# A change to a kernel

A Trainium2 kernel in raw Bass. Each change is traced through the code before it is run; then its result is given, and at the end why.

## The inputs

The reference program's inputs, by name, type and shape:

~~~text
x: float32 [8, 256, 512]
ctx_2048: float32 [8, 256, 512]
L0_xattn_Wq: float32 [256, 256]
L0_xattn_bq: float32 [256]
L0_xattn_Wk: float32 [256, 256]
L0_xattn_bk: float32 [256]
L0_xattn_Wv: float32 [256, 256]
L0_xattn_bv: float32 [256]
L0_xattn_Wo: float32 [256, 256]
L0_xattn_bo: float32 [256]
L0_ffn_rms_weight: float32 [512]
L0_ffn_router_w: float32 [512, 8]
L0_ffn_w_gate: float32 [8, 512, 256]
L0_ffn_w_up: float32 [8, 512, 256]
L0_ffn_w_down: float32 [8, 256, 512]
L0_ffn_sw_gate: float32 [512, 256]
L0_ffn_sw_up: float32 [512, 256]
L0_ffn_sw_down: float32 [256, 512]
~~~

## The kernel

This version passes the check below. Parts that the changes do not touch are left out, as marked.

~~~python
from contextlib import ExitStack
import concourse.bass as bass
from concourse import mybir
ALU = mybir.AluOpType
ACT = mybir.ActivationFunctionType
BF16 = mybir.dt.bfloat16
F32 = mybir.dt.float32
F32R = mybir.dt.float32r
I32 = mybir.dt.int32
AX_X = mybir.AxisListType.X
P = 128
B, C, T = 8, 256, 512
KCH = 16
SCALE = float(KCH) ** -0.5
HALVES = 2 * B
HH = 8
CT = C // P
TT = T // P
# ... lines 19 to 33 left out
FIRST = 3
NBUF = 4
LN_EPS, RMS_EPS = 1e-5, 1e-6
E, F, D = 8, 256, T
FT, DT = F // P, D // P
NTILE = B * C // P
TOPK = 2
BLOCKS = NTILE * TOPK + E - 1
GT = 4
GROUPS = NTILE // GT
STORED = 8
YCUT = 2
DY = D // YCUT
def xattn_ffn_kernel(nc, x, ctxt, wqkv_t, wo_t, bias_cols, rms_w, router_t, gate_up, down,
                     sh_gate_up, sh_down, *outs):
    x_t = x.rearrange("b (o p) t -> b p o t", p=P)
    c_t = ctxt.rearrange("b (o p) t -> b p o t", p=P)
    parts_dram = nc.dram_tensor("parts_dram", [NBUF, 2, PARTS, P, T], F32, kind="Internal").ap()
    den_dram = nc.dram_tensor("den_dram", [HH, T], F32, kind="Internal").ap()
    rec_dram = nc.dram_tensor("rec_dram", [HH, T], F32, kind="Internal").ap()
    num_dram = nc.dram_tensor("num_dram", [HH // GH, GH, KCH, T], F32, kind="Internal").ap()
    h_rows = nc.dram_tensor("h_rows", [NTILE * P + P, D], F32, kind="Internal").ap()
    out_t = [out[0:NTILE * P, :].rearrange("(n p) t -> n p t", p=P) for out in outs]
    rows_dram = nc.dram_tensor("rows_dram", [NBUF, PARTS, HH * TT, P], F32, kind="Internal").ap()
    with ExitStack() as outer:
        def sem(name):
            return outer.enter_context(nc.semaphore(name))
        def sb(name, shape, dt=F32, stack=outer):
# ... lines 62 to 68 stand in the diff
        rs_a = sb("rs_a", [P, B * CT])
        rs_b = sb("rs_b", [P, B * CT])
        rs_c = sb("rs_c", [P, B * CT])
        with ExitStack() as same_place:
            pv_raw = sb("pv_raw", [P, 2, HH // GH, T], F32, same_place)
        act_parts = sb("act_parts", [P, 2 * HH // GH * T], F32R)
        with ExitStack() as same_place:
            attn = sb("attn", [P, 2, CT, T], F32, same_place)
        attn_low = sb("attn_low", [P, 2, CT, T], F32R)
        recip = sb("recip", [P, T])
        den = sb("den", [P, HH * T // P])
        bo_all = sb("bo_all", [P, CT])
        bias = sb("bias", [P, 4, CT])
        bqk, bo_col, bv_col = bias[:, 0:2, :], bias[:, 2, :], bias[:, 3, :]
        w_o = sb("w_o", [P, CT, C])
        warm = sb("warm", [P, 1])
        with ExitStack() as same_place:
            sh_gu = sb("sh_gu", [P, DT, 2 * F], F32, same_place)
        c_high = sb("c_high", [P, 2, CT, T], F32R)
        with ExitStack() as same_place:
# ... lines 89 to 95 stand in the diff
            rows_or_down = sb("rows_or_down", [P, NTILE * D], F32, same_place)
        stacks = sb("stacks", [P, NTILE * D], F32R)
        with ExitStack() as same_place:
            early = sb("early", [P, NTILE * D], F32, same_place)
        down_high = sb("down_high", [P, NTILE * D], F32R)
        front_ps = outer.enter_context(nc.psum_tensor("front_ps", [P, 3, T], F32))
        tr_ps = front_ps[:, 0:2, :]
        lg_ps = front_ps[:, 2, 0:NTILE * E].rearrange("p (t e) -> p t e", e=E)
        h_all = rows_or_down[:, :].rearrange("p (t d) -> p t d", d=D)
        ht_all = early[:, :].rearrange("p (g a t) -> p g a t", a=DT, t=GT * P)
        h_part = sem("h_part")
        h_ready = sem("h_ready")
        h_stored = sem("h_stored")
        h_turned = sem("h_turned")
        ht_ready = sem("ht_ready")
        lg_ready = sem("lg_ready")
        attn_ctx = ExitStack()
        def asb(name, shape, dt=F32):
            return sb(name, shape, dt, attn_ctx)
        def aps(name, shape, dt=F32):
            return attn_ctx.enter_context(nc.psum_tensor(name, shape, dt))
        STACK = PAIRS * T
        taken = {"early": 0}
        def piece(size):
            low = taken["early"]
            taken["early"] = low + size
            return early[:, low:low + size]
        def stack(name, i):
            if i < 2:
                low = STACK * (i + 2 * (name == "k_stack"))
                return stacks[:, low:low + STACK].rearrange("p (h t) -> p h t", t=T)
            return asb(f"{name}{i}", [P, PAIRS, T], F32R)
        q_stack = [stack("q_stack", i) for i in range(NBUF)]
# ... lines 129 to 135 stand in the diff
        xn_low = down_high[:, 2 * CT * T:3 * CT * T].rearrange("p (o t) -> p o t", t=T)
        qk32 = piece(2 * T).rearrange("p (i t) -> p i t", t=T)
        parts = piece(2 * PARTS * T).bitcast(F32R).rearrange("p (i s t) -> p i s t", i=2, t=T)
        v_t = [piece(TT * HH * 32).rearrange("p (s h k) -> p s h k", s=TT, k=32) for i in range(2)]
        v_t += [asb(f"v_t{i}", [P, TT, HH, 32]) for i in range(2, NBUF)]
        probs = asb("probs", [P, 2, 4, T])
        negmax = asb("negmax", [P, 2, HH * TT])
        nm_parts = asb("nm_parts", [HH * TT, PARTS, P], F32R)
        with ExitStack() as same_place:
            w_t = sb("w_t", [P, 3, CT, C], F32, same_place)
        w_low = asb("w_low", [P, 3, CT, C], F32R)
        w_high = asb("w_high", [P, 3, CT, C], F32R)
        smax_ps = front_ps
        st_ps = aps("st_ps", [P, STBUF, T])
        pv_ps = aps("pv_ps", [P, T])
        proj_ps = aps("proj_ps", [P, T])
        ident_ready = sem("ident_ready")
        v_ones = sem("v_ones")
        w_loaded = sem("w_loaded")
        wv_loaded = sem("wv_loaded")
        wo_loaded = sem("wo_loaded")
        b_loaded = sem("b_loaded")
        c_loaded = [sem(f"c_loaded{i}") for i in range(2)]
        x_loaded = [sem(f"x_loaded{b}") for b in range(B)]
# ... lines 160 to 163 left out
        scale_ready = sem("scale_ready")
# ... lines 165 to 168 left out
        attn_high_ready = sem("attn_high_ready")
        attn_split = sem("attn_split")
# ... lines 171 to 177 left out
        low_ready = sem("low_ready")
# ... lines 179 to 188 left out
        nm_parts_ready = sem("nm_parts_ready")
# ... lines 190 to 196 left out
        zeros_ready = sem("zeros_ready")
        dump_cleared = sem("dump_cleared")
# ... lines 199 to 206 left out
        y_ready = sem("y_ready")
        stats_ready = sem("stats_ready")
        x1_ready = sem("x1_ready")
        FIRST_UNITS = (2, 4, 8, 10)
# ... lines 211 to 221 left out
        def halves_at(pieces, u):
            for i, units in enumerate(pieces):
                if u in units:
                    return i, [j for j, unit in enumerate(units) if unit == u]
# ... lines 226 to 229 left out
        def value_batch(s):
            return s // 2 + 1 if s % 2 == 0 and s // 2 + 1 < B else None
# ... lines 232 to 240 left out
        def turns(n):
            return n + 2
        def values_before(s):
            return 2 * min((s - 1) // 2 + 2, B) if s > 0 else 2
# ... lines 245 to 248 left out
        LAST = CT * (B - 1)
        EARLY = LAST - CT
        count = {"step": 0}
        def out_batch(s):
            return (s - 3) // 2 if s % 2 == 1 and s >= 3 else None
# ... lines 254 to 263 left out
        def den_in(sp, n):
            sp.wait_ge(den_written, 16 * (n + 1))
            sp.dma_start(den[:, :], den_dram.rearrange("h (q r) -> (h q) r", r=HH * T // P)
                         ).then_inc(den_loaded, 16)
        def num_in(sp, n):
            sp.wait_ge(num_written, 16 * GH * (n + 1))
            if n >= 4:
                sp.wait_ge(x1_ready, X1_START + CT * (n // 2 - 1))
            sp.dma_start(attn[:, n // 2 % 2, n % 2, :],
                         num_dram.rearrange("g j k t -> (g j k) t")).then_inc(num_loaded, 16)
        def rec_out(sp, n):
            sp.wait_ge(den_inverted, n + 1)
            sp.wait_ge(attn_ready, ATTN_START + n)
            sp.dma_start(rec_dram.rearrange("h (q r) -> (h q) r", r=HH * T // P), den[:, :]
                         ).then_inc(rec_written, 16)
        def rec_in(sp, n):
            sp.wait_ge(rec_written, 16 * (n + 1))
            sp.dma_start(recip[:, :], rec_dram.rearrange("h (o t) -> h o t", o=1).broadcast_to([HH, KCH, T])
                         ).then_inc(rec_loaded, 16)
        def project_out(pe, b, o, kt, bank):
            if kt == 0 and o == 0:
                pe.wait_ge(attn_ready, ATTN_START + 2 * (b + 1))
                pe.wait_ge(vt_copied, values_before(2 * b + 3))
                pe.wait_ge(nm_parts_ready, turns(min(2 * b + 4, HALVES - 1)))
                pe.wait_ge(qk32_ready, 2 * min(2 * b + 7, HALVES))
            if kt == 0 and (b > 0 or o > 0):
                pe.wait_ge(x1_ready, X1_START + 2 * b + o)
            cols = slice(o * P, (o + 1) * P)
# ... lines 292 to 300 stand in the diff
                mm = nc.tensor.matmul(bank, w_o[:, kt, cols], attn[:, b % 2, kt, :],
                                      start=(kt == 0), stop=(kt == CT - 1))
            if kt == CT - 1:
                mm.then_inc(y_ready, 1)
        def chained(dve, ins):
            count["step"] += 1
            ins.then_inc(dve_step, 1)
            dve.wait_ge(dve_step, count["step"])
        def row_stats(dve, lo, hi):
            for b in range(lo // CT, hi // CT):
                dve.wait_ge(x_loaded[b], 16)
                for t in range(CT * b, CT * (b + 1)):
                    last = nc.vector.bn_stats(stats[:, t, :], x_sb[:, t, :])
            chained(dve, last)
        def row_variance(dve, lo, hi, scale=1.0, eps=LN_EPS):
            for t in range(lo, hi):
                last = nc.vector.bn_aggr(mv[:, t, :], stats[:, t, :])
            chained(dve, last)
            chained(dve, nc.vector.tensor_scalar(rs_a[:, lo:hi], mv[:, lo:hi, 1], scale, eps, ALU.mult, ALU.add))
        def rstd_guess(dve, lo, hi):
            chained(dve, nc.vector.tensor_scalar(rs_b[:, lo:hi].bitcast(I32), rs_a[:, lo:hi].bitcast(I32), 1, None,
                                                 ALU.arith_shift_right))
            chained(dve, nc.vector.tensor_scalar(rs_b[:, lo:hi].bitcast(I32), rs_b[:, lo:hi].bitcast(I32), -1.0, float(0x5F3759DF),
                                                 ALU.mult, ALU.add))
        def rstd_step(dve, lo, hi, i, done=None):
            chained(dve, nc.vector.tensor_tensor(rs_c[:, lo:hi], rs_b[:, lo:hi], rs_b[:, lo:hi], ALU.mult))
            chained(dve, nc.vector.scalar_tensor_tensor(out=rs_c[:, lo:hi], in0=rs_c[:, lo:hi], scalar=-0.5, in1=rs_a[:, lo:hi],
                                                        op0=ALU.mult, op1=ALU.mult))
            last = nc.vector.scalar_tensor_tensor(out=(rs_b if i < NEWTON - 1 else rstd)[:, lo:hi], in0=rs_c[:, lo:hi], scalar=1.5,
                                                  in1=rs_b[:, lo:hi], op0=ALU.add, op1=ALU.mult)
            if done is None:
                chained(dve, last)
            else:
                last.then_inc(done, 1)
        def row_rstd(dve, lo, hi):
            rstd_guess(dve, lo, hi)
            for i in range(NEWTON):
                rstd_step(dve, lo, hi, i)
# ... lines 339 to 346 left out
        def divide(eng, n):
            eng.wait_ge(rec_loaded, 16 * (n + 1))
            eng.wait_ge(num_loaded, 16 * (n + 1))
            half = attn[:, n // 2 % 2, n % 2, :]
            eng.tensor_tensor(half, half, recip[:, :], ALU.mult).then_inc(attn_ready, 1)
        def residual(dve, b, o, bank):
            dve.wait_ge(y_ready, 2 * b + o + 1)
# ... lines 354 to 359 left out
        def make_h(dve, t):
            nc.vector.scalar_tensor_tensor(out=h_all[:, t, :], in0=x_sb[:, t, :], scalar=mv[:, t, 0:1], in1=rms_bc[:, :],
                                           op0=ALU.subtract, op1=ALU.mult).then_inc(h_part, 1)
# ... lines 363 to 379 left out
        def logits(pe, t):
            pe.wait_ge(ht_ready, t + 1)
            for a in range(DT):
                mm = nc.tensor.matmul(lg_ps[:, t, :], ht_all[:, t // GT, a, t % GT * P:(t % GT + 1) * P], w_rt[:, a, :],
# ... lines 384 to 388 left out
        def rows_half_out(eng, g):
            eng.wait_ge(nm_parts_ready, g + 1)
# ... lines 391 to 399 left out
        with nc.Block() as block:
            @block.sync
            def _(sp):
# ... lines 403 to 411 left out
                def write_part(n, i):
                    sp.wait_ge(low_ready, 2 * n + i + 1)
                    sp.dma_start(parts_dram[n % NBUF, i].rearrange("s p t -> p s t"),
                                 parts[:, i, :, :].bitcast(F32)).then_inc(parts_written[i], 16)
                def load_stack(n, i):
# ... lines 417 to 421 left out
                    for tile in range(TILES):
                        low, high = HALFP * tile, PAIRS * T * tile
                        both = rows[:, :, high:high + PAIRS * T].rearrange("s k f -> (s k) f")
                        one = rows[0, :, high:high + PAIRS * T]
# ... lines 426 to 429 left out
                                     ).then_inc(stack_loaded[n % NBUF], 16)
                def rows_out(n):
                    sp.wait_ge(nm_parts_ready, turns(n))
                    sp.dma_start(rows_dram[n % NBUF].rearrange("s r t -> r s t"),
                                 nm_parts[:, :, :].bitcast(F32)).then_inc(rows_written, 16)
                def rows_in(n):
                    sp.wait_ge(rows_written, 16 * turns(n))
                    by_tile = rows_dram[n % NBUF].rearrange("s (g c j) t -> s c g (j t)", g=GROUPS2, c=TILES)
                    for tile in range(TILES):
                        low = HALFP * tile + SROWS
                        sp.dma_start(q_stack[n % NBUF][low:low + PARTS, :, :].rearrange("p (g h) t -> p g (h t)", g=GROUPS2).bitcast(F32),
                                     by_tile[:, tile, :, :]).then_inc(rows_loaded[n % NBUF], 16)
                for n in range(FIRST):
                    for i in range(2):
                        write_part(n, i)
                    for i in range(2):
                        if n < FIRST - 1:
                            load_stack(n, i)
                sp.wait_ge(first_loaded, 16 * TILES)
                rows_half_out(sp, 1)
                load_stack(FIRST - 1, 0)
# ... lines 451 to 458 stand in the diff
                        numerators_out(sp, s - 1)
                        den_in(sp, s - 1)
                        num_in(sp, s - 1)
                    if proj:
                        write_part(s + 3, 0)
                        if not spread(s):
                            load_stack(s + 3, 0)
                            write_part(s + 3, 1)
                    if s + 1 < HALVES:
                        rows_out(s + 1)
                    if proj and spread(s):
                        load_stack(s + 3, 0)
                    if s > 0:
                        rec_out(sp, s - 1)
                    if s + 1 < HALVES:
                        rows_in(s + 1)
                    if proj and spread(s):
                        write_part(s + 3, 1)
                    if s > 0:
                        rec_in(sp, s - 1)
# ... lines 479 to 484 stand in the diff
                        sp.dma_start(sh_dn[:, :, :], sh_down).then_inc(shared_loaded, 16)
            @block.gpsimd
            def _(pool):
                for b in range(2):
                    nc.gpsimd.dma_start(c_sb[:, b, :, :], c_t[b]).then_inc(c_loaded[b], 16)
                nc.gpsimd.memset(ident[:, :], 0.0).then_inc(ident_ready, 1)
                pool.wait_ge(ident_ready, 1)
                nc.gpsimd.affine_select(out=ident[:, :], in_=ident[:, :], compare_op=ALU.not_equal, fill=1.0,
                                        base=0, pattern=[[-1, P]], channel_multiplier=1).then_inc(ident_ready, 1)
                pool.wait_ge(ident_ready, 2)
                nc.gpsimd.memset(probs[0:PARTS, 0, :, :], 1.0).then_inc(ones_set, 1)
                for i in range(2):
                    nc.gpsimd.memset(v_t[i][:, :, :, KCH:32], 1.0).then_inc(v_ones, 1)
                def high(n, i):
                    pool.wait_ge(qk32_ready, 2 * n + i + 1)
                    pool.wait_ge(parts_written[i], 16 * n)
                    nc.gpsimd.tensor_copy(parts[:, i, 0, :], qk32[:, i, :]).then_inc(high_ready, 1)
                def low(n, i):
                    pool.wait_ge(high_ready, 2 * n + i + 1)
                    nc.gpsimd.tensor_tensor(parts[:, i, 1, :], qk32[:, i, :], parts[:, i, 0, :].bitcast(F32),
                                            ALU.subtract).then_inc(low_ready, 1)
                def normalize(b):
                    pool.wait_ge(qk_ready, 4 * b)
                    pool.wait_ge(xn_ready, 2)
                    if b >= 4:
                        pool.wait_ge(scale_ready, 1)
                    for ct in range(CT):
                        t = CT * b + ct
                        last = nc.gpsimd.tensor_scalar(xn[:, ct, :], x_sb[:, t, :], mv[:, t, 0:1], rstd[:, t:t + 1],
                                                       ALU.subtract, ALU.mult)
                    last.then_inc(xn_ready, 1)
                def split_xn(b):
                    pool.wait_ge(xn_ready, b + 1)
                    nc.gpsimd.tensor_copy(xn_high[:, :, :], xn).then_inc(xn_high_ready, 1)
                    pool.wait_ge(xn_high_ready, b - 1)
# ... lines 520 to 530 stand in the diff
                    pool.wait_ge(c_high_ready, b - 1)
                    nc.gpsimd.tensor_tensor(c_low[:, b % 2, :, :], c_sb[:, b % 2, :, :], c_high[:, b % 2, :, :].bitcast(F32),
                                            ALU.subtract).then_inc(c_split, 1)
                def split_w(i, lo, hi):
                    nc.gpsimd.tensor_copy(w_high[:, lo:hi, :, :], w_t[:, lo:hi, :, :]).then_inc(w_high_ready, 1)
                    pool.wait_ge(w_high_ready, i + 1)
                    nc.gpsimd.tensor_tensor(w_low[:, lo:hi, :, :], w_t[:, lo:hi, :, :], w_high[:, lo:hi, :, :].bitcast(F32),
                                            ALU.subtract).then_inc(w_split, 1)
                for n in range(FIRST):
                    for i in range(2):
                        if n == FIRST - 1:
                            high(n, i)
                        low(n, i)
# ... lines 544 to 549 stand in the diff
                        nc.gpsimd.dma_start(c_sb[:, b % 2, :, :], c_t[b]).then_inc(c_loaded[b % 2], 16)
                    if s + 3 < HALVES:
                        for i in range(2):
                            high(s + 3, i)
                            low(s + 3, i)
                    if s % 2 == 0 and b < B:
                        split_c(b)
                        normalize(b)
                        split_xn(b)
                    if s == 0:
                        pool.wait_ge(qk_ready, 2 * (FIRST + 1))
                        split_w(0, 0, 2)
                        pool.wait_ge(v_ready, 2 * 2)
                        split_w(1, 2, 3)
                    if s == 1:
                        pool.wait_ge(wo_loaded, 16)
                        nc.gpsimd.tensor_copy(w_o_high[:, :, :], w_o[:, :, :]).then_inc(wo_high_ready, 1)
# ... lines 567 to 574 stand in the diff
                    if s > 0:
                        divide(pool, s - 1)
                    if s == 1:
                        pool.wait_ge(zeros_ready, 1)
                        nc.gpsimd.dma_start(h_rows[NTILE * P:, :], zeros[:, :]).then_inc(dump_cleared, 16)
                        for i in range(YCUT):
                            nc.gpsimd.dma_start(outs[i][NTILE * P:, :], zeros[:, 0:DY]).then_inc(dump_cleared, 16)
                pool.wait_ge(dump_cleared, 16 * (1 + YCUT))
            @block.scalar
            def _(act):
                def qk_bias(n, i):
# ... lines 586 to 593 stand in the diff
                    act.wait_ge(v_ready, 2 * b + r + 1)
                    if b >= 2:
                        act.wait_ge(pv_done, STEPS * (2 * b - 2))
                    pieces = proj_ps[:, :].rearrange("p (s c h k) -> p s c h k", s=2, c=2, k=KCH)
                    for half in range(2):
                        last = nc.scalar.activation(v_t[(2 * b + half) % NBUF][:, 2 * r:2 * r + 2, :, 0:KCH],
                                                    pieces[:, :, half, :, :], ACT.Copy)
                    last.then_inc(vt_copied, 1)
                act.wait_ge(b_loaded, 16)
                nc.scalar.activation(warm[:, :], bias[:, 0, 0:1], ACT.Exp, scale=0.0).then_inc(warmed, 1)
                act.wait_ge(warmed, 1)
                for n in range(2):
                    qk_bias(n, 0)
                    qk_bias(n, 1)
                v_copy(0, 0)
                v_copy(0, 1)
                act.wait_ge(ones_set, 1)
                for i in range(NBUF):
                    for tile in range(TILES):
                        low = HALFP * tile + SROWS
                        act.dma_start(k_stack[i][low:low + PARTS, :, :].bitcast(F32), probs[0:PARTS, 0, :, :]
                                      ).then_inc(ones_loaded, 16)
# ... lines 616 to 626 left out
                for s in range(HALVES):
                    proj = s + 3 < HALVES
                    for u in range(UNITS):
# ... lines 630 to 639 left out
                        if u == 0 and spread(s - 1) and value_batch(s - 1) is not None:
                            v_copy(value_batch(s - 1), 1)
                        if proj and ended_at(kq_units(s), u) is not None:
                            qk_bias(s + 3, ended_at(kq_units(s), u))
                        if value_batch(s) is not None and ended_at(late_units(s), u) is not None:
# ... lines 645 to 647 left out
            def _(pe):
                pe.wait_ge(zeros_ready, 1)
                for _ in range(4):
                    nc.tensor.matmul(pv_ps[:, :], zeros[:, 0:P], zeros[:, :], start=True, stop=True)
                pe.wait_ge(w_loaded, 16)
                def filler(bank):
                    nc.tensor.matmul(bank, zeros[:, 0:P], zeros[:, 0:bank.shape[-1]], start=True, stop=True)
                def project_qk(n, i, kts=range(CT)):
                    s = n - 3
                    if i == 0 and 0 in kts:
# ... lines 658 to 662 left out
                        if s >= 0:
                            pe.wait_ge(nm_parts_ready, turns(s))
                            pe.wait_ge(vt_copied, values_before(s))
                            pe.wait_ge(x1_ready, X1_START + CT * outputs_before(s))
                    elif 0 in kts:
                        pe.wait_ge(qk32_ready, 2 * n + 1)
                        pe.wait_ge(xn_ready, n // 2 + 1)
                        if spread(s):
                            pe.wait_ge(nm_parts_ready, turns(s + 1))
                    b, cols = n // 2, slice((n % 2) * P, (n % 2) * P + P)
                    if b < 2:
                        src = c_sb[:, b % 2, :, :] if i == 0 else xn
                        for kt in kts:
                            mm = nc.tensor.matmul(proj_ps[:, :], w_t[:, i, kt, cols], src[:, kt, :],
                                                  start=(kt == 0), stop=(kt == CT - 1))
                    else:
# ... lines 679 to 685 left out
                        for kt in kts:
                            for j, (w, src) in enumerate(((w_high, high), (w_high, low), (w_low, high))):
                                mm = nc.tensor.matmul(proj_ps[:, :], w[:, i, kt, cols], src[:, kt, :],
                                                      start=(kt == 0 and j == 0), stop=(kt == CT - 1 and j == PRODUCTS - 1))
                    if CT - 1 in kts:
                        mm.then_inc(qk_ready, 1)
                def project_v(b, r, tiles=(0, 1)):
                    if 0 in tiles:
                        if r == 1:
                            pe.wait_ge(vt_copied, 2 * b + 1)
                        else:
                            pe.wait_ge(qk32_ready, 4 * (b + 1))
                            if b >= 2:
                                pe.wait_ge(nm_parts_ready, turns(2 * b - 1))
                    for i in tiles:
# ... lines 701 to 704 left out
                        for kt in range(CT):
                            if b < 2:
                                mm = nc.tensor.matmul(there, c_sb[:, b % 2, kt, here], w_t[:, 2, kt, :],
                                                      start=(kt == 0), stop=(kt == CT - 1))
                            else:
                                for j, (src, w) in enumerate(((c_high, w_high), (c_high, w_low), (c_low, w_high))):
                                    mm = nc.tensor.matmul(there, src[:, b % 2, kt, here], w[:, 2, kt, :],
                                                          start=(kt == 0 and j == 0), stop=(kt == CT - 1 and j == PRODUCTS - 1))
# ... lines 713 to 726 left out
                def turn_first(g):
                    if g == 0:
                        pe.wait_ge(qk32_ready, 2 * FIRST)
                    else:
                        pe.wait_ge(nm_parts_ready, 1)
# ... lines 732 to 777 left out
                for o in range(CT):
                    for kt in range(CT):
                        mm = nc.tensor.matmul(st_ps[:, 0, o:o + 1], w_o[:, kt, o * P:(o + 1) * P], bv_col[:, kt:kt + 1],
                                              start=(kt == 0), stop=(kt == CT - 1))
# ... lines 782 to 785 left out
                for u in range(0, UNITS, TILES):
                    max_pass(0, u)
                    max_pass(0, u + 1)
                    if u in FIRST_UNITS:
                        i, kt = FIRST_UNITS.index(u) // CT, FIRST_UNITS.index(u) % CT
                        project_qk(2, i, (kt,))
# ... lines 792 to 802 left out
                for s in range(HALVES):
                    for u in range(0, UNITS, TILES):
                        scores(s, u)
                        scores(s, u + 1)
                        while passed < maxima_until(s, u):
                            max_pass(passed // UNITS, passed % UNITS)
                            passed += 1
                        if u % GH == 0 and STEPS * s + u // GH >= 1:
                            pv(STEPS * s + u // GH - 1)
                        i, kts = halves_at(kq_units(s), u)
                        if s + 3 < HALVES and kts:
                            project_qk(s + 3, i, kts)
                        if u == turn_unit(s) and s + 1 < HALVES:
                            turn_max(s + 1)
                        i, parts_here = halves_at(late_units(s), u)
                        if value_batch(s) is not None and parts_here:
                            project_v(value_batch(s), i, parts_here)
                        if out_batch(s) is not None:
                            for kt in parts_here:
                                project_out(pe, out_batch(s), i, kt, proj_ps[:, :])
                        if s == 0 and u == 0:
                            filler(pv_ps[:, :])
                        if s == 1 and u in (18, 22, 26, 30):
                            pe.wait_ge(nm_parts_ready, turns(s + 1))
# ... lines 827 to 832 stand in the diff
                        e = early_step(s, u)
                        if e == 0:
                            pe.wait_ge(front_loaded, 16 * 2)
                        if e is not None and 1 <= e <= EARLY:
                            turn_h(pe, e - 1)
                        if e is not None and 2 <= e <= EARLY + 1:
                            logits(pe, e - 2)
                pv(STEPS * HALVES - 1)
            @block.vector
            def _(dve):
                def normalize(b):
                    if b > 0:
                        dve.wait_ge(qk_ready, 4 * b)
                    for ct in range(CT):
                        t = CT * b + ct
                        last = nc.vector.tensor_scalar(xn[:, ct, :], x_sb[:, t, :], mv[:, t, 0:1], rstd[:, t:t + 1],
                                                       ALU.subtract, ALU.mult)
                    last.then_inc(xn_ready, 1)
                def high(n, i):
                    dve.wait_ge(qk32_ready, 2 * n + i + 1)
                    if n > 0:
                        dve.wait_ge(parts_written[i], 16 * n)
                    nc.vector.tensor_copy(parts[:, i, 0, :], qk32[:, i, :]).then_inc(high_ready, 1)
                def maxima(n, u):
                    dve.wait_ge(s_ready, UNITS * n + u + 1)
                    if u == 0 and n >= 2:
                        dve.wait_ge(nm_turned, turns(n - 2))
# ... lines 860 to 863 left out
                def max_parts(i, units):
# ... lines 865 to 869 left out
                    nc.vector.tensor_tensor(nm_parts[0:units, 1, :], proj_ps[0:units, 0:P], nm_parts[0:units, 0, :].bitcast(F32),
                                            ALU.subtract).then_inc(nm_parts_ready, 1)
                nc.vector.memset(zeros[:, :], 0.0).then_inc(zeros_ready, 1)
# ... lines 873 to 886 left out
                for u in range(UNITS):
                    maxima(0, u)
                    if u == 1:
                        dve.wait_ge(bo_ready, 1)
                        nc.vector.tensor_tensor(bo_all[:, :], bo_col[:, :], st_ps[:, 0, 0:CT], ALU.add).then_inc(x1_ready, X1_START)
                    if u == HALF_UNITS + 5:
                        max_parts(0, HALF_UNITS)
                for u in range(AHEAD):
                    maxima(1, u)
                    if u == 1:
                        max_parts(1, HALF_UNITS)
                def row_stats_of(b, o):
                    t = CT * b + o
                    dve.wait_ge(x1_ready, X1_START + t + 1)
                    nc.vector.bn_stats(stats[:, t, :], x_sb[:, t, :]).then_inc(stats_ready, 1)
                found = UNITS + AHEAD
                for s in range(HALVES):
                    for u in range(0, UNITS, TILES):
                        while found < maxima_until(s, u):
                            maxima(found // UNITS, found % UNITS)
                            found += 1
# ... lines 908 to 919 stand in the diff
                            residual(dve, out_batch(s - 1), 1, proj_ps[:, :])
                            row_stats_of(out_batch(s - 1), 1)
                        if u == parts_unit(s) and s + 1 < HALVES:
                            max_parts(s + 2, UNITS)
                        if out_batch(s) is not None and ended_at(late_units(s), u) is not None:
                            residual(dve, out_batch(s), ended_at(late_units(s), u), proj_ps[:, :])
                            row_stats_of(out_batch(s), ended_at(late_units(s), u))
                        if s == HALVES - 2 and u == 0:
                            dve.wait_ge(stats_ready, EARLY)
                            dve.wait_ge(xn_ready, B)
                            token_variance(dve, 0, EARLY)
                        if s == HALVES - 2 and u == 2:
                            rstd_guess(dve, 0, EARLY)
                        if s == HALVES - 2 and u in (4, 6, 8):
                            rstd_step(dve, 0, EARLY, (u - 4) // 2)
                        e = early_step(s, u)
                        if e == 0:
                            dve.wait_ge(front_loaded, 16 * 2)
                            dve.wait_ge(st_ready, UNITS * (HALVES - 2))
                            dve.wait_ge(pv_done, STEPS * (HALVES - 2))
                            dve.wait_ge(qk_ready, 2 * HALVES)
                            dve.wait_ge(v_ready, 2 * B)
                            dve.wait_ge(low_ready, 2 * HALVES)
                            for i in range(2):
                                dve.wait_ge(parts_written[i], 16 * HALVES)
                        if e is not None and e < EARLY:
                            make_h(dve, e)
                        if e is not None and 1 <= e <= EARLY:
# ... lines 948 to 950 left out
        token_ctx = ExitStack()
        def tsb(name, shape, dt=F32):
            return sb(name, shape, dt, token_ctx)
# ... lines 954 to 958 left out
        w_dn_high = down_high[:, :].rearrange("p (e a d) -> p e a d", e=E, a=FT)
        silu_g = attn[:, 0, :, :]
        sh_act = pv_raw
        act_gu = zeros[:, 0:F]
# ... lines 963 to 966 left out
        h_t = attn[:, 1, :, :].rearrange("p r (a t) -> p r a t", a=DT)
# ... lines 968 to 989 left out
        free = rows_or_down[:, KEPT * FT * D:].bitcast(BF16)
# ... lines 991 to 994 left out
        before = tsb("before", [P, P], BF16)
        ones_bf = tsb("ones_bf", [P, P], BF16)
        cnt_all = tps("cnt_all", [P, D])
# ... lines 998 to 1033 left out
        y_added = [sem(f"y_added{i}") for i in range(YCUT)]
# ... lines 1035 to 1037 left out
        with nc.Block() as block:
            @block.sync
            def _(sp):
# ... lines 1041 to 1051 left out
                def store_base(t):
                    sp.wait_ge(shared_added, t + 1)
                    for i in range(YCUT):
# ... lines 1055 to 1063 left out
                sp.wait_ge(base_first, 16 * YCUT * 2 * RING)
                sp.wait_ge(base_rest, 16 * YCUT * (NTILE - 2 * RING))
            @block.gpsimd
            def _(pool):
# ... lines 1068 to 1083 left out
                pool.wait_ge(base_first, 16 * YCUT * 2 * RING)
                for k in range(RING):
                    gather(k)
                pool.wait_ge(dump_cleared, 16 * (1 + YCUT))
                pool.wait_ge(base_rest, 16 * YCUT * (NTILE - 2 * RING))
                for k in range(BLOCKS):
                    pool.wait_ge(y_copied, k + 1)
                    for i in range(YCUT):
# ... lines 1092 to 1098 left out
                for i in range(YCUT):
                    pool.wait_ge(y_added[i], 16 * BLOCKS)
            @block.scalar
            def _(act):
# ... lines 1103 to 1130 left out
                def y_copy(k):
                    act.wait_ge(dn_ready, k + 1)
                    if k >= RING:
                        for i in range(YCUT):
# ... lines 1135 to 1138 left out
                act.wait_ge(base_first, 16 * YCUT * 2 * RING)
# ... lines 1140 to 1153 left out
            def _(pe):
# ... lines 1155 to 1177 left out
                def out_last(o):
                    pe.wait_ge(ht_ready, EARLY + 1 + o)
                    for kt in range(CT):
                        project_out(pe, B - 1, o, kt, tr_ps[:, o, :])
# ... lines 1182 to 1233 left out
                def down(k, expert):
# ... lines 1235 to 1239 left out
                    for a in range(FT):
                        for i, (act, w) in enumerate(((act_high, w_dn_high), (act_high, w_dn_low), (act_low, w_dn_high))):
# ... lines 1242 to 1279 left out
            def _(dve):
# ... lines 1281 to 1306 left out
                for o in range(CT):
                    residual(dve, B - 1, o, tr_ps[:, o, :])
# ... lines 1309 to 1316 left out
                def by_expert(ap):
                    return ap.rearrange("p (t o) -> p t o", o=1).broadcast_to([P, NTILE, E])
                def by_tile(ap):
                    return ap.rearrange("p (o e) -> p o e", o=1).broadcast_to([P, NTILE, E])
# ... lines 1321 to 1335 left out
                V.tensor_tensor(small[:, 2, :], small[:, 1, :], small[:, 0, :], ALU.subtract).then_inc(gap_ready, 1)
# ... lines 1337 to 1339 left out
                for s in (1, 2, 4, 8):
                    V.tensor_copy(dst[:, 0:s, :], src[:, 0:s, :])
                    chained(dve, V.tensor_tensor(dst[:, s:NTILE, :], src[:, s:NTILE, :], src[:, 0:NTILE - s, :], ALU.add))
                    src, dst = dst, (PB if dst is PA else PA)
# ... lines 1344 to 1346 left out
                chained(dve, V.tensor_tensor(blk[:, 0:NTILE, :],
                                             total.rearrange("p (o e) -> p o e", o=1).broadcast_to([P, NTILE, E]),
                                             blk_e[:, 0:NTILE].rearrange("p (t o) -> p t o", o=1).broadcast_to([P, NTILE, E]),
# ... lines 1350 to 1354 left out
                for s in (1, 2, 4):
                    V.tensor_copy(dst[:, 0:s], src[:, 0:s])
                    chained(dve, V.tensor_tensor(dst[:, s:E], src[:, s:E], src[:, 0:E - s], ALU.add))
                    src, dst = dst, (spare if dst is na else na)
                ends, first = src, dst
                chained(dve, V.tensor_tensor(first, ends, nb, ALU.subtract))
                chained(dve, V.tensor_scalar(first, first, float(P), None, ALU.mult))
                chained(dve, V.tensor_tensor(POS, run, TOT, ALU.subtract))
                chained(dve, V.tensor_tensor(POS, POS, by_tile(first), ALU.add))
                chained(dve, V.tensor_tensor(POS, POS, cnt_ps[:, 0, :, :], ALU.add))
                for c, m in enumerate((M1, M2)):
                    chained(dve, V.tensor_tensor(LG, m, POS, ALU.mult))
                    chained(dve, V.tensor_reduce(small[:, 8 + c, :], LG, AX_X, ALU.add))
                def by_slot(ap, n):
                    return ap.rearrange("p (s o) -> p s o", o=1).broadcast_to([P, SLOTS, n])
# ... lines 1370 to 1374 left out
                for c in range(TOPK):
                    done = V.tensor_tensor(slot_i[:, 3, c * NTILE:(c + 1) * NTILE], ids_i[:, 0:NTILE],
                                           slot_i[:, 2, c * NTILE:(c + 1) * NTILE], ALU.subtract)
# ... lines 1378 to 1388 left out
                chained(dve, V.tensor_tensor(wf[:, 1, :], wf[:, 0, :], vals[:, :, 2], ALU.subtract))
                chained(dve, V.tensor_copy(vals[:, :, 3], wf[:, 1, :]))
                chained(dve, V.tensor_tensor(vals[:, :, 4], wf[:, 1, :], vals[:, :, 3], ALU.subtract))
                dve.wait_ge(h_stored, 16 * NTILE)
                dve.wait_ge(h_turned, NTILE)
                chained(dve, V.tensor_tensor(is_block, iota_bf[:, 0:BLOCKS].rearrange("p (o k) -> p o k", o=1).broadcast_to([P, SLOTS, BLOCKS]),
# ... lines 1395 to 1402 left out
                V.tensor_tensor(in_part, iota_bf[:, :].rearrange("p (o q) -> p o q", o=1).broadcast_to([P, SLOTS, P]),
                                by_slot(place[:, 0, :], P), ALU.is_equal).then_inc(places_ready, 1)
                chained(dve, V.tensor_tensor(blk[:, 0:BLOCKS, 0:E - 1],
                                             iota[:, 0:BLOCKS].rearrange("p (t o) -> p t o", o=1).broadcast_to([P, BLOCKS, E - 1]),
                                             ends[:, 0:E - 1].rearrange("p (o e) -> p o e", o=1).broadcast_to([P, BLOCKS, E - 1]),
# ... lines 1408 to 1421 left out
                def split_down(e):
                    dve.wait_ge(wdn_high, e + 1)
                    V.tensor_tensor(w_dn_low[:, e, :, :], w_dn[:, e, :, :], w_dn_high[:, e, :, :].bitcast(F32),
                                    ALU.subtract).then_inc(wdn_low, 1)
# ... lines 1426 to 1428 left out
                def turn_copy(k):
# ... lines 1430 to 1434 left out
                    V.tensor_tensor(act_low, at_ps[:, :, :], act_high.bitcast(F32), ALU.subtract).then_inc(actT_ready, 1)
# ... lines 1436 to 1444 left out
def kernel(**inputs):
# ... lines 1446 to 1448 left out
    def turned(w):
        return np.asarray(w).T.reshape(CT, P, C).transpose(1, 0, 2)
# ... lines 1451 to 1453 left out
    def column(b):
        return np.asarray(b).reshape(CT, P).T
# ... lines 1456 to 1467 left out
    laid["rms_w"] = inputs["L0_ffn_rms_weight"]
    laid["router_t"] = by_row(inputs["L0_ffn_router_w"])
# ... lines 1470 to 1479 left out
    for i in range(YCUT):
        args.append(nc.dram_tensor(f"out_{i}", (B * C + P, DY), F32, kind="ExternalOutput").ap())
    xattn_ffn_kernel(nc, *args)
    r = run_bass_kernel_spmd(nc, [arrays], core_ids=[0])
    return np.concatenate([r.results[0][f"out_{i}"][:B * C] for i in range(YCUT)], axis=-1).reshape(B, C, T)
~~~

## The check

Each version is built for the chip and then run in the instruction-level simulator with its race detector on. The run must end, and the outputs must be finite and agree with the reference within bounds. A version can fail by a data race, a semaphore race, a deadlock, NaN or inf, wrong values, a read of memory that it has not written, or a refusal by the build. The simulator fills memory that was never written with NaN and refuses most reads of bytes that still belong to an earlier tile.

## Change 1, to the kernel above

~~~diff
--- before.py
+++ after.py
@@ -62,7 +62,9 @@
             return stack.enter_context(nc.sbuf_tensor(name, shape, dt))
         x_sb = sb("x_sb", [P, B * CT, T])
         ident = sb("ident", [P, P])
-        zeros = sb("zeros", [P, D])
+        with ExitStack() as same_place:
+            zeros = sb("zeros", [P, D], F32, same_place)
+        attn_high = [sb("attn_high0", [P, T], F32R)]
         stats = sb("stats", [P, B * CT, 6])
         mv = sb("mv", [P, B * CT, 2])
         rstd = sb("rstd", [P, B * CT])
@@ -89,7 +91,9 @@
             sh_dn = sb("sh_dn", [P, FT, D], F32, same_place)
         xn_high = sb("xn_high", [P, CT, T], F32R)
         w_rt = sb("w_rt", [P, DT, E])
-        rms_bc = sb("rms_bc", [P, D])
+        with ExitStack() as same_place:
+            rms_bc = sb("rms_bc", [P, D], F32, same_place)
+        attn_high += [sb("attn_high1", [P, T], F32R)]
         front_loaded = sem("front_loaded")
         shared_loaded = sem("shared_loaded")
         with ExitStack() as same_place:
@@ -129,7 +133,6 @@
         k_stack = [stack("k_stack", i) for i in range(NBUF)]
         c_sb = piece(2 * CT * T).rearrange("p (i o t) -> p i o t", i=2, t=T)
         xn = piece(CT * T).rearrange("p (o t) -> p o t", t=T)
-        attn_high = down_high[:, 3 * CT * T:3 * CT * T + 2 * T].rearrange("p (i t) -> p i t", t=T)
         w_o_high = asb("w_o_high", [P, CT, C], F32R)
         w_o_low = asb("w_o_low", [P, CT, C], F32R)
         c_low = down_high[:, 0:2 * CT * T].rearrange("p (i o t) -> p i o t", i=2, t=T)
@@ -292,9 +295,9 @@
             if b < B - 2:
                 if kt == 0 and o == 0:
                     pe.wait_ge(wo_split, 1)
-                    pe.wait_ge(attn_split, b + 1)
-                for j, (w, a) in enumerate(((w_o_high, attn_high[:, kt, :]), (w_o_high, attn_low[:, b % 2, kt, :]),
-                                            (w_o_low, attn_high[:, kt, :]))):
+                    pe.wait_ge(attn_split, CT * (b + 1))
+                for j, (w, a) in enumerate(((w_o_high, attn_high[kt][:, :]), (w_o_high, attn_low[:, b % 2, kt, :]),
+                                            (w_o_low, attn_high[kt][:, :]))):
                     mm = nc.tensor.matmul(bank, w[:, kt, cols], a, start=(kt == 0 and j == 0),
                                           stop=(kt == CT - 1 and j == PRODUCTS - 1))
             else:
@@ -451,8 +454,6 @@
                 rows_half_in(sp, 1, rows_loaded[0])
                 load_stack(FIRST - 1, 1)
                 load_x(4, B)
-                sp.dma_start(rms_bc[:, :], rms_w.rearrange("(o d) -> o d", o=1).broadcast_to([P, D])).then_inc(front_loaded, 16)
-                sp.dma_start(w_rt[:, :, :], router_t).then_inc(front_loaded, 16)
                 for s in range(HALVES):
                     proj = s + 3 < HALVES
                     if s > 0:
@@ -479,6 +480,9 @@
                     if proj:
                         load_stack(s + 3, 1)
                     if s == HALVES - 3:
+                        sp.wait_ge(y_ready, CT * (B - 2))
+                        sp.dma_start(rms_bc[:, :], rms_w.rearrange("(o d) -> o d", o=1).broadcast_to([P, D])).then_inc(front_loaded, 16)
+                        sp.dma_start(w_rt[:, :, :], router_t).then_inc(front_loaded, 16)
                         sp.wait_ge(qk_ready, 2 * HALVES)
                         sp.wait_ge(v_ready, 2 * B)
                         sp.dma_start(sh_gu[:, :, :], sh_gate_up).then_inc(shared_loaded, 16)
@@ -520,11 +524,17 @@
                     nc.gpsimd.tensor_tensor(xn_low, xn, xn_high[:, :, :].bitcast(F32), ALU.subtract).then_inc(xn_split, 1)
                 def split_attn(b):
                     pool.wait_ge(attn_ready, ATTN_START + 2 * (b + 1))
-                    pool.wait_ge(low_ready, 2 * min(2 * b + 7, HALVES))
-                    nc.gpsimd.tensor_copy(attn_high[:, :, :], attn[:, b % 2, :, :]).then_inc(attn_high_ready, 1)
-                    pool.wait_ge(attn_high_ready, b + 1)
-                    nc.gpsimd.tensor_tensor(attn_low[:, b % 2, :, :], attn[:, b % 2, :, :], attn_high[:, :, :].bitcast(F32),
-                                            ALU.subtract).then_inc(attn_split, 1)
+                    if b == 0:
+                        pool.wait_ge(dump_cleared, 16 * (1 + YCUT))
+                        pool.wait_ge(nm_parts_ready, turns(3))
+                    else:
+                        pool.wait_ge(y_ready, CT * b)
+                    for kt in range(CT):
+                        half = attn[:, b % 2, kt, :]
+                        nc.gpsimd.tensor_copy(attn_high[kt][:, :], half).then_inc(attn_high_ready, 1)
+                        pool.wait_ge(attn_high_ready, CT * b + kt + 1)
+                        nc.gpsimd.tensor_tensor(attn_low[:, b % 2, kt, :], half, attn_high[kt][:, :].bitcast(F32),
+                                                ALU.subtract).then_inc(attn_split, 1)
                 def split_c(b):
                     pool.wait_ge(c_loaded[b % 2], 16 * (b // 2 + 1))
                     nc.gpsimd.tensor_copy(c_high[:, b % 2, :, :], c_sb[:, b % 2, :, :]).then_inc(c_high_ready, 1)
@@ -544,6 +554,8 @@
                 for i in range(2, NBUF):
                     nc.gpsimd.memset(v_t[i][:, :, :, KCH:32], 1.0).then_inc(v_ones, 1)
                 for s in range(HALVES):
+                    if out_batch(s) is not None and out_batch(s) < B - 2:
+                        split_attn(out_batch(s))
                     b = (s + 4) // 2
                     if s % 2 == 0 and b < B:
                         pool.wait_ge(v_ready, 2 * (b - 1))
@@ -567,8 +579,9 @@
                         pool.wait_ge(wo_high_ready, 1)
                         nc.gpsimd.tensor_tensor(w_o_low[:, :, :], w_o[:, :, :], w_o_high[:, :, :].bitcast(F32),
                                                 ALU.subtract).then_inc(wo_split, 1)
-                    if out_batch(s) is not None and out_batch(s) < B - 2:
-                        split_attn(out_batch(s))
+                    if s == HALVES - 2:
+                        pool.wait_ge(y_ready, CT * (B - 2))
+                        nc.gpsimd.memset(zeros[:, :], 0.0).then_inc(zeros_ready, 1)
                     if s == HALVES - 1:
                         for t in range(STORED):
                             store_h(pool, t)
@@ -586,8 +599,6 @@
                     act.wait_ge(qk_ready, 2 * n + i + 1)
                     if n > 0:
                         act.wait_ge(low_ready, 2 * n + i - 1)
-                    if i == 0 and n >= FIRST + 1 and out_batch(n - 4) is not None:
-                        act.wait_ge(y_ready, CT * (out_batch(n - 4) + 1))
                     nc.scalar.activation(qk32[:, i, :], proj_ps[:, :], ACT.Identity,
                                          bias=bqk[:, i, n % 2:n % 2 + 1]).then_inc(qk32_ready, 1)
                 def v_copy(b, r):
@@ -827,6 +838,7 @@
                             filler(proj_ps[:, :])
                         if s == HALVES - 2 and u in (2, 6, 10, 14):
                             pe.wait_ge(x1_ready, X1_START + CT * outputs_before(s))
+                            pe.wait_ge(zeros_ready, 2)
                             if u > turn_unit(s):
                                 pe.wait_ge(nm_parts_ready, turns(s + 1))
                             filler(proj_ps[:, :])
@@ -908,12 +920,12 @@
                         if s in (1, 2) and u in (16, 24):
                             t = 4 * CT + 2 * CT * (s - 1) + (u - 16) // 4
                             row_stats(dve, t, t + CT)
-                        if s == 3 and u == 14:
+                        if s == 3 and u == 20:
                             row_variance(dve, 4 * CT, B * CT)
-                        if s == 3 and u == 16:
+                        if s == 3 and u == 22:
                             rstd_guess(dve, 4 * CT, B * CT)
-                        if s == 3 and u in (20, 22, 24):
-                            rstd_step(dve, 4 * CT, B * CT, (u - 20) // 2, scale_ready if u == 24 else None)
+                        if s == 3 and u in (24, 26, 28):
+                            rstd_step(dve, 4 * CT, B * CT, (u - 24) // 2, scale_ready if u == 28 else None)
                         if u == 10 and s > 0:
                             invert(dve, s - 1)
                         if u == 0 and spread(s - 1) and out_batch(s - 1) is not None:
~~~

### Trace

1. The hunks, in order.
- `zeros` moves into a `same_place` stack, followed by the new F32R tensor `attn_high0` [128, 512].
- `rms_bc` likewise, followed by `attn_high1`.
- The view of `attn_high` inside `down_high` is removed.
- `project_out`: the `attn_split` wait becomes `CT * (b + 1)`; the operands become `attn_high[kt][:, :]`.
- SP: the `rms_bc` and `w_rt` loads move to s = 13, behind `y_ready >= 12`.
- `split_attn`: the `low_ready` wait goes; new waits on `dump_cleared`, `nm_parts_ready` and `y_ready`; a copy and a subtract per `kt`.
- The `split_attn` call moves to the top of Pool's trip; a new `memset(zeros)` at s = 14.
- `qk_bias` loses its `y_ready` wait.
- The PE filler at s = 14 waits `zeros_ready >= 2`.
- DVE's rstd chain at s = 3 moves from u = 14..24 to u = 20..28.

2. Layout. `zeros` is freed when its stack closes, so `attn_high0` takes the same bytes; both are 512 × 4 = 2048 bytes a partition. The same holds for `rms_bc` and `attn_high1`. SBUF does not grow. The operands stay F32R in SBUF, read by Pool through `.bitcast(F32)` and by PE as the moving operand with 512 columns into one bank.

3. Counts. CT = 2, B = 8, HALVES = 16. `out_batch(s)` gives b = 0 at s = 3, b = 5 at s = 13 and b = 6 at s = 15. The split runs for b < 6.
- `attn_high_ready` is awaited at 2b + kt + 1: 1, 2 for b = 0 and 11, 12 for b = 5, one increment per copy.
- `attn_split` reaches 2(b + 1) after batch b, which is PE's wait.
- `y_ready` rises once per (b, o), so 2b means batches up to b − 1 are projected, and 12 means batches 0..5 are.

The numbers agree with the waits.

4. Can Pool block at the top of its trip? At s = 3, `split_attn(0)` needs `attn_ready >= ATTN_START + 2`. `divide(pool, 0)` and `divide(pool, 1)` were issued at the ends of trips 1 and 2, so both precede it. `dump_cleared >= 48` comes from the three DMAs of trip 1. `nm_parts_ready >= turns(3) = 5` comes from `max_parts(s + 2, UNITS)` at DVE's s = 2: two early calls give 2, and trips 0, 1, 2 give 3, 4, 5. That needs PE's `turn_max(3)` in trip 2, which needs Pool's work of trip 2 at most. For b = 1 at s = 5, `y_ready >= 2` needs `project_out(0)`. Its wait `qk32_ready >= 14` depends on `low_ready >= 12` from Pool's trip 2 (`low(5, 1)`). It needs nothing from Pool's trip 5. No cycle shows here.

5. Does the first write of `attn_high0` race with readers of `zeros`?
- The three dump DMAs are covered by the full count 48.
- The four warm-up matmuls and the fillers at s = 0 and at s = 1 (u = 18..30) precede `turn_max(3)` of trip 2 in PE order. The Trainium skill, "PSUM — Partial Sum Buffer", states that matmuls start and complete in program order. DVE's `max_parts` reads `proj_ps` after the turn; its wait lines are left out. Pool's wait for 5 then follows all these reads.
- DVE's first `memset(zeros)` is ordered through `zeros_ready >= 1`, which Pool waited for in trip 1.

The suspicion closes on `pool.wait_ge(nm_parts_ready, turns(3))`.

6. Overwrites for b ≥ 1. The copy into `attn_high[kt]` follows PE's reads of batch b − 1 by `pool.wait_ge(y_ready, CT * b)`. It also follows Pool's own subtract of batch b − 1: that subtract raised `attn_split`, PE waited for it, and then raised `y_ready`. `attn_low[:, b % 2]` was last read in batch b − 2 and is covered by the same wait. Within a trip each subtract waits for its copy through `attn_high_ready`.

7. The second `memset(zeros)`. At s = 14 Pool waits `y_ready >= 12`, so every PE read of `attn_high0` is done, and so is the subtract of batch 5. Can 12 be reached? `project_out(5)` runs in PE's trip 13. It needs `split_attn(5)` from Pool's trip 13 and `qk32_ready >= 32`, which needs `low_ready >= 30`, already given by `low(14, 1)` in trip 11. The filler's wait for `zeros_ready >= 2` sits at u = 2 of trip 14, after `x1_ready >= X1_START + CT * outputs_before(14)`. `outputs_before` and `spread` are left out. DVE's spread residual stands at `u == 0`, ahead of u = 2. The fillers then read bytes freshly written under the name `zeros`.

8. Is `zeros_ready` ambiguous? The waits for 1 (PE at its start, Pool in trip 1) are passed before the second increment. Pool issues that increment itself, after `y_ready >= 12`, which PE raises long after its first wait. The value 2 needs both increments.

9. `rms_bc` after `attn_high1`. The load waits `y_ready >= 12` at the end of SP's trip 13, so PE's reads and Pool's last subtract are done. The whole tensor is rewritten under its own name. Readers wait `front_loaded >= 32` at e = 0, which is both DMAs in full. DVE's other waits at e = 0 (`st_ready >= UNITS * 14`) place it in trip 14 or later. Does PE need SP's trip 14 before finishing batch 5? `rows_in(14)` and `load_stack(15, ·)` were issued in trips 13 and 12, before the wait. `early_step` is left out, so the exact u of e = 0 cannot be set against a spread projection.

10. The removed waits. `low_ready` in `split_attn` and `y_ready` in `qk_bias` remain to be accounted for. The old `attn_high` sat at `down_high[3072:4096]`. `early` shares those bytes, and its first pieces are `c_sb` 0:2048, `xn` 2048:3072 and `qk32` 3072:4096. The old `attn_high` therefore aliased `qk32`, and both waits guarded that alias, which is gone. `qk32` keeps `act.wait_ge(low_ready, 2 * n + i - 1)` against its overwrite. `proj_ps` keeps `qk_ready` for ACT's read and the `x1_ready`, `qk32_ready` and `vt_copied` waits on PE.

11. The later rstd chain. `scale_ready` now rises at DVE's s = 3, u = 28. u steps by TILES and even values up to 30 occur in PE's identical loop. The consumer is `normalize(4)` in Pool's trip 4. PE needs `xn_ready >= 5` at `project_qk(8, 1)` in trip 5, so nothing in DVE's trip 3 waits on it. `row_stats` in trips 1 and 2 still precede `row_variance`. The residual of batch 4 at s = 11 writes `x_sb` much later. The last step still has index (28 − 24) // 2 = 2.

12. Later use. `act_gu = zeros[:, 0:F]` in the second block finds bytes last written under `zeros`; its lines are left out.

13. Weighing. No printed line gives a certain fault. Possible ones, in order met: a race at the first `attn_high0` copy against the s = 1 fillers, then a cycle around `y_ready >= 12` that depends on unseen schedule helpers. The riskiest new access is that first `tensor_copy(attn_high[kt][:, :], half)` over `zeros`, closed by the waits on `dump_cleared >= 48` and `nm_parts_ready >= turns(3)`. The forecast is that the version passes.

Verdict before the run: it passes the check (chance of passing: 73 in 100).

### Result

The version passed the check. It also gave the right result on a Trainium2 chip.

## Why change 1 passed

A near version read memory that it had not written, or went out of bounds:

~~~text
RuntimeError: Attempt to read data for sbuf tensor zeros (id: 8) accessed memory that's potentially conflicting with
  - attn_high0 (line 62, 
~~~

From that version to this one:

~~~diff
--- before.py
+++ after.py
@@ -580,4 +580,7 @@
                         nc.gpsimd.tensor_tensor(w_o_low[:, :, :], w_o[:, :, :], w_o_high[:, :, :].bitcast(F32),
                                                 ALU.subtract).then_inc(wo_split, 1)
+                    if s == HALVES - 2:
+                        pool.wait_ge(y_ready, CT * (B - 2))
+                        nc.gpsimd.memset(zeros[:, :], 0.0).then_inc(zeros_ready, 1)
                     if s == HALVES - 1:
                         for t in range(STORED):
@@ -836,4 +839,5 @@
                         if s == HALVES - 2 and u in (2, 6, 10, 14):
                             pe.wait_ge(x1_ready, X1_START + CT * outputs_before(s))
+                            pe.wait_ge(zeros_ready, 2)
                             if u > turn_unit(s):
                                 pe.wait_ge(nm_parts_ready, turns(s + 1))
~~~

The change gives one set of SBUF bytes two names: `zeros` is freed by its `same_place` stack, and `attn_high0` takes its 512 × 4 = 2048 bytes a partition. From `split_attn(0)` at s = 3 to `split_attn(5)` at s = 13, Pool writes them as `attn_high[0]`. PE's `filler(proj_ps[:, :])` at s = 14, u in (2, 6, 10, 14), still reads `zeros[:, 0:P]`. In the earlier passing kernel `zeros` had its own bytes, so DVE's first memset served every filler.

The deciding rule is the checker's: most reads are refused while the bytes still belong to another tensor. The near version's message shows it: a read of `zeros` conflicting with `attn_high0`. The part printed names no instruction; the reader is likely the filler at s = 14, u = 2.

Two additions close this. `nc.gpsimd.memset(zeros[:, :], 0.0).then_inc(zeros_ready, 1)` rewrites the bytes under their old name, behind `pool.wait_ge(y_ready, CT * (B - 2))`. That value, 12, follows PE's last read of `attn_high0` in batch 5. `pe.wait_ge(zeros_ready, 2)` holds the filler until the memset has finished.

The earlier readers of `zeros` are ordered before the first copy by `dump_cleared >= 48` and `nm_parts_ready >= turns(3)`, which is 5. This version was also right on a chip; the near version on a chip: not run.

The trace in hindsight. The forecast was right. Step 7 decided it: it tied the s = 14 fillers to the second memset and to `zeros_ready >= 2`. Step 13 named the first copy over `zeros` as the riskiest access; the near version failed instead at a read of `zeros` after `attn_high0` was written. Steps 4, 7 and 9 rested on the left-out `spread`, `outputs_before` and `early_step`, step 5 on the left-out waits of `max_parts`, step 12 on the left-out uses of `act_gu`. The pass settles both doubts of step 13 for this run: no race was reported at the first copy, and the waits on `y_ready >= 12` formed no cycle.

To carry over. When a change places a new tensor on the bytes of an old one, list every later read under the old name, filler matmuls included. Most of those that read bytes last written through the new tensor need a rewrite under the old name first, ordered after the new tensor's last reader and awaited by the reading engine, or another source to read.
